# A change to a kernel

A Trainium2 kernel in raw Bass. Each change is traced through the code before it is run; then its result is given, and at the end why.

## The inputs

From the reference program:

~~~python
kernel_name = 'mk_lm_tower_d1_tok_ids1024_r4_e086c0'
~~~

The reference program's inputs, by name, type and shape:

~~~text
x: int32 [4, 2048]
L0_tok_emb_0: float32 [5000, 256]
L0_tok_proj_0: float32 [256, 256]
L0_tok_emb_1: float32 [5000, 64]
L0_tok_proj_1: float32 [256, 64]
L0_tok_emb_2: float32 [15000, 16]
L0_tok_proj_2: float32 [256, 16]
L0_tok_emb_3: float32 [7000, 4]
L0_tok_proj_3: float32 [256, 4]
L0_attn_Wq: float32 [256, 256]
L0_attn_Wk: float32 [256, 256]
L0_attn_Wv: float32 [256, 256]
L0_attn_Wo: float32 [256, 256]
L0_attn_fmq_w: float32 [32, 32]
L0_attn_fmq_b: float32 [32]
L0_attn_fmk_w: float32 [32, 32]
L0_attn_fmk_b: float32 [32]
L0_attn_rms_w: float32 [32]
L0_ffn_router_prob: float32 [4, 512, 4]
L0_ffn_norm_w: float32 [256]
L0_ffn_norm_b: float32 [256]
L0_ffn_q_w: float32 [256, 256]
L0_ffn_q_b: float32 [256]
L0_ffn_k_w: float32 [256, 256]
L0_ffn_k_b: float32 [256]
L0_ffn_v_w: float32 [256, 256]
L0_ffn_v_b: float32 [256]
L0_ffn_o_w: float32 [256, 256]
L0_ffn_o_b: float32 [256]
~~~

## The kernel

This version passes the check below. Parts that the changes do not touch are left out, as marked.

~~~python
import concourse.bass as bass
from concourse import mybir
from contextlib import ExitStack
import numpy as np
F32 = mybir.dt.float32
F32R = mybir.dt.float32r
I32 = mybir.dt.int32
ALU = mybir.AluOpType
ACT = mybir.ActivationFunctionType
AX = mybir.AxisListType
P = 128
B, T, D, H, E = 4, 2048, 256, 8, 4
DH = D // H
KD = D // P
NB = T // E
TB = NB // P
CUT = [0, 5000, 10000, 25000, 32000]
# ... lines 18 to 22 left out
PAIRS = H // 2
NK = [2, 1, 1, 1]
MK = [[128, 128], [128], [64], [32]]
class Chain:
    def __init__(self, eng, sem):
        self.eng, self.sem, self.k = eng, sem, 0
    def link(self, ins):
        self.k += 1
        ins.then_inc(self.sem, 1)
        self.eng.wait_ge(self.sem, self.k)
def rsqrt(dve, chain, out, v, half):
    chain.link(dve.tensor_scalar(out.bitcast(I32), v.bitcast(I32), -0.5, float(0x5F3759DF),
                                 ALU.mult, ALU.add))
    for step in range(3):
        chain.link(dve.tensor_tensor(half, v, out, ALU.mult))
        chain.link(dve.scalar_tensor_tensor(half, half, -0.5, out, ALU.mult, ALU.mult))
        chain.link(dve.scalar_tensor_tensor(out, half, 1.5, out, ALU.add, ALU.mult))
def split_product(pe, out, left, right, first, last):
# ... lines 41 to 47 stand in the diff
            return ctx.enter_context(nc.sbuf_tensor(name, shape, dt))
        sems = {}
        def sem(name):
            if name not in sems:
                sems[name] = ctx.enter_context(nc.semaphore("s1_" + name))
            return sems[name]
        bank = [ctx.enter_context(nc.psum_tensor(f"tb{i}", [P, 512], F32)) for i in range(8)]
        ident = sb("ident", [P, P])
        mask = sb("mask", [P, 4, P])
        bq_feat = sb("bq_feat", [P, 1])
        bk_feat = sb("bk_feat", [P, 1])
# ... lines 59 to 64 stand in the diff
        member = sb("member", [P, 4, B * T // P])
        s_proj = [sb(f"s_proj{i}", [P, 3, D], F32R) for i in range(2)]
# ... lines 67 to 74 left out
        def index_block(dve, f, par):
            dve.tensor_copy(idx_blk[:, par, :, :], index[:, :, 4 * f:4 * f + 4]).then_inc(sem("indexed"), 1)
# ... lines 77 to 83 left out
        with ExitStack() as setup:
            def tmp(name, shape, dt=F32):
                return setup.enter_context(nc.sbuf_tensor(name, shape, dt))
# ... lines 87 to 97 left out
            wo_s = tmp("wo_s", [P, KD, D])
# ... lines 99 to 105 stand in the diff
                loaded_splits.append(([x[:, 0:2, :] for x in s_proj], proj_t[:, 0:2, :]))
                loaded_splits.append(([x[0:TAIL, 2, :] for x in s_proj], proj_t[0:TAIL, 2, :]))
                loaded_splits.append(([x[:, :, :] for x in s_wo], wo_s[:, :, :]))
                combined_splits = [([x[:, k, :] for x in dst], bank[2 * k + i][:, :])
                                   for k in range(KD) for i, dst in enumerate((s_wq, s_wk))]
                rows = lambda w: w.rearrange("(k p) n -> p k n", p=P)
                column = lambda v: v.rearrange("(p a) -> p a", a=1)
                @block.sync
                def _(sp):
                    sp.dma_start(tokens[:, :], a["tokens"]).then_inc(sem("tokens_loaded"), 16)
                    loads = [(wq_rows[:, :, :], rows(a["Wq"])), (wk_rows[:, :, :], rows(a["Wk"])),
                             (wv_t[:, :, :], rows(a["Wv_t"])), (fq_t[:, :, :], rows(a["q_w_t"])),
                             (fk_t[:, :, :], rows(a["k_w_t"])), (fv_t[:, :, :], rows(a["v_w_t"])),
# ... lines 119 to 125 stand in the diff
                    for dst, src in loads:
                        sp.dma_start(dst, src).then_inc(sem("loaded"), 16)
                @block.gpsimd
                def _(pool):
                    pool.memset(ident[:, :], 0.0).then_inc(sem("const"), 1)
                    pool.memset(mask[:, :, :], 1.0).then_inc(sem("const"), 1)
                    pool.wait_ge(sem("const"), 2)
                    pool.affine_select(out=ident[:, :], in_=ident[:, :], compare_op=ALU.not_equal, fill=1.0,
                                       base=0, pattern=[[-1, P]], channel_multiplier=1).then_inc(sem("const"), 1)
                    pool.affine_select(out=mask[:, :, :], in_=mask[:, :, :], compare_op=ALU.is_ge, fill=0.0,
                                       base=0, pattern=[[0, 4], [1, P]], channel_multiplier=-1)\
                        .then_inc(sem("const"), 1)
                    pool.wait_ge(sem("indexed"), 1)
                    gather(pool, 0)
                @block.scalar
                def _(act):
# ... lines 142 to 146 left out
                    for j in range(4):
                        rows32 = slice(DH * j, DH * j + DH)
                        for dst, src in ((rms_col, "rms_w"), (bq_feat, "fmq_b"), (bk_feat, "fmk_b")):
                            act.dma_start(dst[rows32, :], column(a[src])).then_inc(sem("by_head_loaded"), 16)
# ... lines 151 to 196 left out
                def _(pe):
                    pe.wait_ge(sem("negated"), 2)
                    pe.wait_ge(sem("loaded"), LOADS * 16)
                    for k in range(KD):
                        for j in range(KD):
                            pe.matmul(bank[2 * k][:, j * 256:j * 256 + 256], wq_rows[:, j, k * P:k * P + P],
                                      fm_q[:, :, :, :].rearrange("p a b c -> p (a b c)"), start=True, stop=True)
                            last = pe.matmul(bank[2 * k + 1][:, j * 256:j * 256 + 256],
                                             wk_rows[:, j, k * P:k * P + P],
                                             fm_k[:, :, :, :].rearrange("p a b c -> p (a b c)"),
                                             start=True, stop=True)
                        last.then_inc(sem("feat_w"), 1)
# ... lines 209 to 232 left out
        h1 = sb("h1", [P, TB, D])
        resid = sb("resid", [P, TB, D])
# ... lines 235 to 237 left out
        hi = sb("hi", [P, 4, NB], F32R)
        lo = sb("lo", [P, 4, NB], F32R)
        v2 = sb("v2", [P, TB, D])
        BLOCKS = B * E
# ... lines 242 to 247 stand in the diff
            old, new, far = n - 1 >= 0, n + 1 < BLOCKS, n + 2 < BLOCKS
# ... lines 249 to 284 left out
        def filled(*use):
            return sem(f"bank{turning[use] % 3}_filled"), turning[use] // 3 + 1
        def emptied(*use):
            return sem(f"bank{turning[use] % 3}_emptied"), turning[use] // 3 + 1
        with nc.Block() as block:
            @block.gpsimd
            def _(pool):
# ... lines 292 to 302 stand in the diff
                    gather(pool, f % 2)
# ... lines 304 to 311 left out
            @block.sync
            def _(sp):
                for n in range(BLOCKS):
# ... lines 315 to 321 stand in the diff
                        sp.dma_start(scr["hi"][row, :, cols], hi[:, j, :].bitcast(F32)).then_inc(sem("hi_stored"), 16)
                        sp.wait_ge(*emptied("qk", n, j))
                        sp.dma_start(scr["lo"][row, :, cols], lo[:, j, :].bitcast(F32)).then_inc(sem("lo_stored"), 16)
                    for half in range(2):
                        sp.wait_ge(*emptied("v2", n, half))
# ... lines 327 to 333 stand in the diff
            @block.tensor
            def _(pe):
                def claim(*use):
                    i = turning[use]
                    if i >= 3:
                        pe.wait_ge(sem(f"bank{i % 3}_emptied"), i // 3)
                    return bank[i % 3]
                def fill(mm, *use):
                    mm.then_inc(filled(*use)[0], 1)
# ... lines 343 to 484 left out
                def values(n):
                    e = n % E
                    for half in range(2):
                        out = claim("v2", n, half)
                        for tile in (2 * half, 2 * half + 1):
                            for k, m in enumerate(MK[e]):
                                mm = split_product(pe, out[:, (tile % 2) * D:(tile % 2) * D + D],
                                                   [x[0:m, k, tile * P:tile * P + P] for x in xn_t],
                                                   [x[0:m, k, :] for x in s_fv], k == 0, k == NK[e] - 1)
                        fill(mm, "v2", n, half)
# ... lines 495 to 703 left out
            def _(dve):
# ... lines 705 to 794 left out
                        dve.wait_ge(sem("resid_ready"), n)
# ... lines 796 to 818 left out
                def values(n):
                    if n:
                        dve.wait_ge(sem("v2_stored"), 32 * n)
                    for half in range(2):
                        dve.wait_ge(*filled("v2", n, half))
                        dve.tensor_tensor(v2[:, 2 * half:2 * half + 2, :],
                                          bank_of("v2", n, half)[:, :].rearrange("p (a b) -> p a b", a=2),
                                          fv_b[:, :].unsqueeze(1).broadcast_to([P, 2, D]), ALU.add)\
                            .then_inc(emptied("v2", n, half)[0], 1)
# ... lines 828 to 886 left out
                first_stats()
# ... lines 888 to 925 stand in the diff
        return [(ahead, i % NMAX + a) for a in range(QB)] if ahead < TASKS else []
    seq, seq_last = [], []
    for kt in range(KT):
# ... lines 929 to 934 left out
    NU = len(seq)
# ... lines 936 to 938 left out
    ctx = ExitStack()
    with ctx:
        def sb(name, shape, dt=F32):
            return ctx.enter_context(nc.sbuf_tensor(name, shape, dt))
        sems = {}
        def sem(name):
            if name not in sems:
                sems[name] = ctx.enter_context(nc.semaphore("s2_" + name))
            return sems[name]
        bank = [ctx.enter_context(nc.psum_tensor(f"ab{i}", [P, 512], F32)) for i in range(8)]
        max_bank, score_bank, out_bank, sum_bank = bank[0:3], bank[3:6], bank[6], bank[7]
        qs = [sb(f"qs{i}", [P, T], F32R) for i in range(3)]
        ks = [sb(f"ks{i}", [P, T], F32R) for i in range(SLOTS)]
        vs = [sb(f"vs{i}", [P, KT, DH]) for i in range(SLOTS)]
        probs = sb("probs", [P, RING, T])
        prob_sum = sb("prob_sum", [P, 2, T])
        ones = sb("ones", [P, DH])
        ident2 = sb("ident2", [P, P])
        part_max = sb("part_max", [P, 2, KT, QB])
        max_parts = sb("max_parts", [P, QB, 2])
# ... lines 959 to 981 stand in the diff
                def load_queries(g):
                    if g >= 3:
                        sp.wait_ge(sem("pv_done"), KT * (g - 2))
                    for j, (b, h, e) in enumerate(tasks[g]):
                        row, cols = 4 * b + 2 * (h // 4), slice(DH * (h % 4), DH * (h % 4) + DH)
                        for n, part in enumerate(("hi", "hi", "lo")):
# ... lines 988 to 1009 stand in the diff
                    sp.dma_start(qs[g % 3][ROWS:NEG, r * 512:r * 512 + 512].bitcast(F32),
                                 neg_rows[:, r, :].bitcast(F32))\
# ... lines 1012 to 1019 stand in the diff
                    load_heads(g + 2, g - 1)
# ... lines 1021 to 1050 stand in the diff
                        p = max(p for p in range(NMAX) if p % 3 == i)
# ... lines 1052 to 1065 stand in the diff
                    mm.then_inc(sem("sum_done"), 1)
                def sem_base(g):
                    return QB + NU * g
                def values(g, kt):
# ... lines 1070 to 1092 stand in the diff
                        i = order.index(unit)
                        if i >= 3:
# ... lines 1095 to 1098 left out
                    for kt in range(KT):
                        made = max_units(g, kt)
                        for j in range(QB):
                            if kt == 0 and j == 0:
                                if g == 0:
                                    pe.wait_ge(sem("unit_emptied"), QB)
                                pe.wait_ge(sem("rows_loaded"), 48 * (g + 1))
# ... lines 1106 to 1112 stand in the diff
                            if i < len(order) and order[i][0] == "maxima":
                                maxima(g + 1, order[i][1], through(order[i]))
                            if made:
# ... lines 1116 to 1128 stand in the diff
                        r = i // KT - 1
# ... lines 1130 to 1140 stand in the diff
                    act.wait_ge(sem("unit_done"), count)
                    act.copy(neg_rows[:, r, :], src[0:8, 0:P]).then_inc(sem("unit_emptied"), 1)
                def copy_out(g):
                    act.wait_ge(sem("pv_done"), KT * (g + 1))
# ... lines 1145 to 1151 stand in the diff
                        if unit == ("scores", 1, 0) and g:
                            copy_out(g - 1)
                        if unit == ("scores", INVERT_AT + 1, 2) and g:
                            spread(g - 1)
                        count = QB + NU * g + i + 1
                        if unit[0] == "maxima":
                            maxima_rows(score_bank[i % 3], unit[1], count)
# ... lines 1159 to 1175 stand in the diff
                    turn(g)
                copy_out(TASKS - 1)
                spread(TASKS - 1)
            @block.gpsimd
            def _(pool):
# ... lines 1181 to 1202 stand in the diff
            @block.vector
            def _(dve):
                def reduce_unit(g, i):
                    qt, j = i // QB, i % QB
# ... lines 1207 to 1210 left out
                    if i % KT == KT - 1:
                        dve.wait_ge(sem("max_reduced"), NMAX * g + i + 1)
                        part = part_max[:, r % 2, QB * r:QB * r + QB, :]
                        whole, rounded = max_parts[:, :, 0], max_parts[:, :, 1].bitcast(F32R)
                        dve.tensor_reduce(neg[:, r % 2, 0, :].bitcast(F32R), part, AX.X, ALU.max, negate=True)
                        dve.tensor_reduce(whole, part, AX.X, ALU.max, negate=True).then_inc(sem("row_max"), 1)
                        dve.tensor_reduce(rounded, part, AX.X, ALU.max).then_inc(sem("row_max"), 1)
                        dve.wait_ge(sem("row_max"), 2 * (QB * g + r) + 2)
                        dve.tensor_reduce(neg[:, r % 2, 1, :], max_parts[:, :, :], AX.X, ALU.add)\
# ... lines 1220 to 1236 stand in the diff
                            back(g - 1)
                    if g:
                        dve.wait_ge(sem("out_ready"), g)
                for i in range(NMAX + QB * LEAD):
                    reduce_unit(i // NMAX, i % NMAX)
                for g in range(TASKS):
# ... lines 1243 to 1349 stand in the diff
    scr = {
        "hi": scratch("scr_hi", (B * 2 * 2, P, T)),
# ... lines 1352 to 1364 stand in the diff
    "proj_0_t": "L0_tok_proj_0", "proj_1_t": "L0_tok_proj_1", "proj_2_t": "L0_tok_proj_2",
# ... lines 1366 to 1392 left out
~~~

## The check

Each version is built for the chip and then run in the instruction-level simulator with its race detector on. The run must end, and the outputs must be finite and agree with the reference within bounds. A version can fail by a data race, a semaphore race, a deadlock, NaN or inf, wrong values, a read of memory that it has not written, or a refusal by the build. The simulator fills memory that was never written with NaN and refuses most reads of bytes that still belong to an earlier tile.

## Change 1, to the kernel above

~~~diff
--- before.py
+++ after.py
@@ -41,7 +41,7 @@
     pe.matmul(out, left[0], right[0], start=first, stop=False)
     pe.matmul(out, left[0], right[1], start=False, stop=False)
     return pe.matmul(out, left[1], right[0], start=False, stop=last)
-def token_stage(nc, a, scr):
+def token_stage(nc, a, scr, out):
     ctx = ExitStack()
     with ctx:
         def sb(name, shape, dt=F32):
@@ -59,6 +59,7 @@
         fq_b = sb("fq_b", [P, KD])
         fk_b = sb("fk_b", [P, KD])
         fv_b = sb("fv_b", [P, D])
+        fo_b = sb("fo_b", [P, D])
         nw = sb("nw", [P, KD])
         nb = sb("nb", [P, KD])
         index = sb("index", [P, 4, B * T // P], I32)
@@ -99,7 +100,7 @@
             fq_t = tmp("fq_t", [P, KD, D])
             fk_t = tmp("fk_t", [P, KD, D])
             fv_t = tmp("fv_t", [P, KD, D])
-            LOADS = 20
+            LOADS = 21
             with nc.Block() as block:
                 loaded_splits = [([x[:, :, :] for x in dst], src[:, :, :]) for dst, src in (
                     (s_wv, wv_t), (s_fq, fq_t), (s_fk, fk_t), (s_fv, fv_t))]
@@ -119,7 +120,8 @@
                              (wo_t[:, :, :], rows(a["Wo_t"])),
                              (proj_t[:, 0:2, :], rows(a["proj_0_t"])), (proj_t[0:64, 2, :], a["proj_1_t"]),
                              (proj_t[64:80, 2, :], a["proj_2_t"]), (proj_t[80:84, 2, :], a["proj_3_t"]),
-                             (fv_b[:, :], a["v_b"].rearrange("(a n) -> a n", a=1).broadcast_to([P, D]))]
+                             (fv_b[:, :], a["v_b"].rearrange("(a n) -> a n", a=1).broadcast_to([P, D])),
+                             (fo_b[:, :], a["o_b"].rearrange("(a n) -> a n", a=1).broadcast_to([P, D]))]
                     for dst, src in [(fq_b, "q_b"), (fk_b, "k_b"), (nw, "norm_w"), (nb, "norm_b")]:
                         loads += [(dst[:, k:k + 1], column(a[src][k * P:(k + 1) * P])) for k in range(KD)]
                     assert len(loads) == LOADS
@@ -242,6 +244,9 @@
         QK = [[0, 1, 2, 3] if e == 0 else [0, 2, 3] for e in range(E)]
         def qk_before(n):
             return sum(len(QK[i % E]) for i in range(n))
+        def resid_before(n):
+            return sum(1 if i % E == 0 else 2 for i in range(n))
+        rows_out = out.rearrange("b (e t p) d -> b e p t d", e=E, p=P)
         def tiles_before(n):
             return sum(NK[i % E] for i in range(n))
         def bank_order(n):
@@ -292,11 +297,16 @@
                 def residual(n):
                     pool.wait_ge(sem("x2_stats"), n + 1)
                     if n:
-                        pool.wait_ge(sem("resid_stored"), 16 * n)
+                        pool.wait_ge(sem("resid_stored"), 16 * resid_before(n))
                     for tile in range(TB):
                         ins = pool.tensor_scalar(resid[:, tile, :], h1[:, tile, :], res_scale[:, tile:tile + 1],
                                                  shift_2[:, 0, tile:tile + 1], ALU.mult, ALU.add)
-                    ins.then_inc(sem("resid_ready"), 1)
+                    ins.then_inc(sem("resid_made"), 1)
+                    pool.wait_ge(sem("resid_made"), n + 1)
+                    m = D >> n % E
+                    pool.tensor_tensor(resid[:, :, 0:m], resid[:, :, 0:m],
+                                       fo_b[:, 0:m].unsqueeze(1).broadcast_to([P, TB, m]), ALU.add)\
+                        .then_inc(sem("resid_ready"), 1)
                 def next_gather(f):
                     pool.wait_ge(sem("indexed"), f + 1)
                     pool.wait_ge(*filled("emb_t", f - 2, 2))
@@ -315,7 +325,10 @@
                     b, e = n // E, n % E
                     cols = slice(e * NB, e * NB + NB)
                     sp.wait_ge(sem("resid_ready"), n + 1)
-                    sp.dma_start(scr["resid"][n, :, :, :], resid[:, :, :]).then_inc(sem("resid_stored"), 16)
+                    m = D >> e
+                    sp.dma_start(scr["resid"][n, :, :, 0:m], resid[:, :, 0:m]).then_inc(sem("resid_stored"), 16)
+                    if e:
+                        sp.dma_start(rows_out[b, e, :, :, m:D], resid[:, :, m:D]).then_inc(sem("resid_stored"), 16)
                     for i, j in enumerate(QK[e]):
                         row = 4 * b + 2 * (j % 2) + j // 2
                         sp.wait_ge(sem("hi_ready"), qk_before(n) + i + 1)
@@ -327,7 +340,7 @@
                     for k in range(KD):
                         sp.dma_start(scr["v"][8 * b + 4 * k + e, :, :, :], v2[:, :, k * P:k * P + P])\
                             .then_inc(sem("v2_stored"), 16)
-                sp.wait_ge(sem("resid_stored"), 16 * BLOCKS)
+                sp.wait_ge(sem("resid_stored"), 16 * resid_before(BLOCKS))
                 sp.wait_ge(sem("hi_stored"), 16 * qk_before(BLOCKS))
                 sp.wait_ge(sem("lo_stored"), 16 * qk_before(BLOCKS))
                 sp.wait_ge(sem("v2_stored"), 32 * BLOCKS)
@@ -888,38 +901,72 @@
                 first_normed(1)
                 for n in range(BLOCKS + 1):
                     turn(n)
-def attention_stage(nc, a, scr, prefetch):
+def attention_stage(nc, a, scr, out):
     KT = T // P
     QB = T // 512
     SCALE = float(D) ** -0.5
     RING = 8
-    BY_PE = [9, 11, 12, 14, 15]
-    BY_POOL = [k for k in range(KT) if k not in BY_PE]
-    NADD = len(BY_POOL) - 1
     NMAX = KT * QB
     LEAD = 2
-    SLOTS = 7
-    TOTAL_AT, INVERT_AT, BACK_AT, OUT_AFTER = 3, 4, 6, 4
+    SLOTS = 8
+    TOTAL_AT, INVERT_AT, BACK_AT, OUT_AFTER, PROJECT_AT = 2, 3, 5, 3, 8
     ROWS = 3 * DH
     NEG = ROWS + 2
-    second = [(b, 1, e) for b in range(B) for e in range(3)]
+    def four(b, h, e):
+        return [(b, h + i, e) for i in range(4)]
+    LATE = B - 1
+    fill_up = [(LATE, 0, 2), (LATE, 1, 2), (LATE, 0, 3)]
     tasks = []
-    for b in range(B):
-        tasks.append([(b, 0, e) for e in range(E)])
-        tasks.append([(b, h, e) for h in (2, 3) for e in range(2)])
-        tasks.append([(b, h, 0) for h in range(4, H)])
-        if b:
-            tasks.append(second[4 * b - 4:4 * b])
+    for b in range(LATE):
+        tasks += [four(b, 0, 0), four(b, 0, 1), [(b, 0, 2), (b, 1, 2), (b, 0, 3), fill_up[b]], four(b, 4, 0)]
+    tasks += [four(LATE, 4, 0), four(LATE, 0, 0), four(LATE, 0, 1)]
     assert sorted(x for task in tasks for x in task) == \
         sorted((b, h, e) for b in range(B) for e in range(E) for h in range(H >> e))
     TASKS = len(tasks)
-    heads, load_of = [], []
+    def by_pe(g):
+        return [11, 12, 13, 14, 15] if g < TASKS - 1 else [7, 9, 11, 12, 13, 14, 15]
+    def by_pool(g):
+        return [kt for kt in range(KT) if kt not in by_pe(g)]
+    NADD = len(by_pool(0)) - 1
+    loads, load_of = [], []
     for g, task in enumerate(tasks):
-        mine = sorted({(b, h) for b, h, e in task})
-        load_of.append([len(heads) + mine.index((b, h)) for b, h, e in task])
-        heads += [(g, b, h) for b, h in mine]
-    slot_of = [[m % SLOTS for m in loads] for loads in load_of]
-    round_of = [[m // SLOTS + 1 for m in loads] for loads in load_of]
+        mine = []
+        for b, h, e in task:
+            have = [m for m, (g0, g1, b1, h1) in enumerate(loads) if (b1, h1) == (b, h) and g1 >= g - 1]
+            if have:
+                loads[have[0]] = (loads[have[0]][0], g, b, h)
+            else:
+                have = [len(loads)]
+                loads.append((g, g, b, h))
+            mine.append(have[0])
+        load_of.append(mine)
+    slot, after = [], []
+    for m, (g0, g1, b, h) in enumerate(loads):
+        if m < SLOTS:
+            slot.append(m)
+            after.append(None)
+        else:
+            last = {slot[i]: i for i in range(m)}
+            oldest = min(last.values(), key=lambda i: (loads[i][1], i))
+            assert loads[oldest][1] < g0
+            slot.append(slot[oldest])
+            after.append(loads[oldest][1])
+    round_of = [slot[:m + 1].count(slot[m]) for m in range(len(loads))]
+    def projection(g):
+        b, h, e = tasks[g][0]
+        if e == 0:
+            return [[("res0", (b, 0), tiles, slice(0, P), ("whole", h // 4), D)] for tiles in ((0, 1), (2, 3))]
+        tiles = (0, 1, 2, 3)
+        if e == 1:
+            return [[("res1", (b, 1), tiles, slice(0, P), ("whole", 0), D // 2)]]
+        lb, lh, le = tasks[g][3]
+        return [[("res2", (b, 2), tiles, slice(0, 2 * DH), ("whole", 0), D // 4),
+                 ("res3", (b, 3), tiles, slice(2 * DH, 3 * DH), ("again", 0), D // 8)],
+                [(f"late{le}", (lb, le), tiles, slice(3 * DH, 4 * DH), ("again", lh), D >> le)]]
+    units_before = [sum(len(projection(i)) for i in range(g)) for g in range(TASKS + 1)]
+    done_in = {part[1]: g for g in range(TASKS) for unit in projection(g) for part in unit}
+    begun_in = {part[1]: g for g in reversed(range(TASKS)) for unit in projection(g) for part in unit}
+    name_of = {part[1]: part[0] for g in range(TASKS) for unit in projection(g) for part in unit}
     def max_units(g, kt):
         i = QB * (kt + LEAD)
         ahead = g + 1 + i // NMAX
@@ -959,23 +1006,18 @@
         neg = sb("neg", [P, 2, 2, QB])
         neg_rows = sb("neg_rows", [8, QB, P], F32R)
         o_raw = sb("o_raw", [P, 512])
-        sums_t = sb("sums_t", [P, 512])
+        wide = sb("wide", [P, 512])
         inv = sb("inv", [P, 512 // DH])
-        inv_wide = sb("inv_wide", [P, 512 // DH, DH])
         inv_rows = sb("inv_rows", [P, 512])
         o_out = sb("o_out", [P, 512])
-        with nc.Block() as block:
-            @block.vector
-            def _(dve):
-                dve.memset(ones[:, :], 1.0)
-                for k in ks:
-                    dve.memset(k[ROWS:NEG, :].bitcast(F32), 1.0)
-            @block.gpsimd
-            def _(pool):
-                pool.memset(ident2[:, :], 0.0).then_inc(sem("zero"), 1)
-                pool.wait_ge(sem("zero"), 1)
-                pool.affine_select(out=ident2[:, :], in_=ident2[:, :], compare_op=ALU.not_equal, fill=1.0,
-                                   base=0, pattern=[[-1, P]], channel_multiplier=1)
+        w_t = sb("ow_t", [P, KD, D])
+        w_again = sb("ow_again", [P, 2, 2 * DH])
+        res = {f"res{e}": sb(f"res{e}", [P, TB, D >> e]) for e in range(E)}
+        res.update({f"late{e}": sb(f"late{e}", [P, TB, D >> e]) for e in (2, 3)})
+        rows_out = out.rearrange("b (e t p) d -> b e p t d", e=E, p=P)
+        def residual(part):
+            name, block, tiles = part[0:3]
+            return res[name][:, tiles[0]:tiles[-1] + 1, :]
         with nc.Block() as block:
             @block.sync
             def _(sp):
@@ -988,22 +1030,33 @@
                             sp.dma_start(qs[g % 3][DH * n:DH * n + DH, j * 512:j * 512 + 512].bitcast(F32),
                                          scr[part][row, cols, e * NB:e * NB + NB]).then_inc(sem(f"q_loaded{g % 3}"), 16)
                 def load_head(m):
-                    g, b, h = heads[m]
-                    slot = m % SLOTS
-                    if m >= SLOTS:
-                        sp.wait_ge(sem("pv_done"), KT * (heads[m - SLOTS][0] + 1))
+                    g0, g1, b, h = loads[m]
+                    if after[m] is not None:
+                        sp.wait_ge(sem("pv_done"), KT * (after[m] + 1))
                     row, cols = 4 * b + 2 * (h // 4) + 1, slice(DH * (h % 4), DH * (h % 4) + DH)
                     for n, part in enumerate(("hi", "lo", "hi")):
-                        sp.dma_start(ks[slot][DH * n:DH * n + DH, :].bitcast(F32), scr[part][row, cols, :])\
-                            .then_inc(sem(f"k_loaded{slot}"), 16)
+                        sp.dma_start(ks[slot[m]][DH * n:DH * n + DH, :].bitcast(F32), scr[part][row, cols, :])\
+                            .then_inc(sem(f"k_loaded{slot[m]}"), 16)
                     for e in range(E):
-                        sp.dma_start(vs[slot][:, TB * e:TB * e + TB, :],
-                                     scr["v"][8 * b + 4 * (h // 4) + e, :, :, cols]).then_inc(sem(f"v_loaded{slot}"), 16)
+                        sp.dma_start(vs[slot[m]][:, TB * e:TB * e + TB, :],
+                                     scr["v"][8 * b + 4 * (h // 4) + e, :, :, cols])\
+                            .then_inc(sem(f"v_loaded{slot[m]}"), 16)
+                def load_residuals(g):
+                    for block in sorted(block for block in begun_in if begun_in[block] == g):
+                        name, (b, e) = name_of[block], block
+                        before = [other for other in done_in if name_of[other] == name and done_in[other] < g]
+                        if before:
+                            sp.wait_ge(sem(name + "_stored"), 16 * len(before))
+                        sp.dma_start(res[name][:, :, :], scr["resid"][4 * b + e, :, :, 0:D >> e])\
+                            .then_inc(sem(name + "_loaded"), 16)
                 def store(g):
-                    sp.wait_ge(sem("out_ready"), g + 1)
-                    for j, (b, h, e) in enumerate(tasks[g]):
-                        sp.dma_start(scr["attn"][8 * b + 4 * (h // 4) + e, DH * (h % 4):DH * (h % 4) + DH, :],
-                                     o_out[DH * j:DH * j + DH, :]).then_inc(sem("out_stored"), 16)
+                    done = sorted(block for block in done_in if done_in[block] == g)
+                    if done:
+                        sp.wait_ge(sem("projected_added"), units_before[g + 1])
+                    for b, e in done:
+                        name = name_of[b, e]
+                        sp.dma_start(rows_out[b, e, :, :, 0:D >> e], res[name][:, :, :])\
+                            .then_inc(sem(name + "_stored"), 16)
                 def maxima(g, r):
                     sp.wait_ge(sem("unit_emptied"), r + 1 if g == 0 else
                                QB + NU * (g - 1) + seq.index(("maxima", r)) + 1)
@@ -1012,8 +1065,8 @@
                         .then_inc(sem("rows_loaded" if r < QB - 1 else "last_rows_loaded"), 16)
                 made = [0]
                 def load_heads(goal, done):
-                    while made[0] < len(heads) and heads[made[0]][0] <= goal and \
-                            (made[0] < SLOTS or heads[made[0] - SLOTS][0] <= done):
+                    while made[0] < len(loads) and loads[made[0]][0] <= goal and \
+                            (after[made[0]] is None or after[made[0]] <= done):
                         load_head(made[0])
                         made[0] += 1
                 def turn(g):
@@ -1021,30 +1074,38 @@
                     if g and g + 2 < TASKS:
                         load_queries(g + 2)
                     for r in range(QB):
-                        if r == QB // 2 and g:
-                            store(g - 1)
+                        if r == QB // 2 and g >= 2:
+                            store(g - 2)
+                        if r == QB // 2:
+                            load_residuals(g)
                         if g + 1 < TASKS:
                             maxima(g + 1, r)
-                load_queries(0)
                 load_heads(0, -1)
                 load_queries(1)
                 load_heads(1, -1)
                 load_queries(2)
                 load_heads(2, -1)
+                sp.dma_start(w_t[:, :, :], a["o_w_t"].rearrange("(k p) n -> p k n", p=P)).then_inc(sem("w_loaded"), 16)
+                for h, q in ((0, 2), (0, 3), (1, 3)):
+                    sp.dma_start(w_again[DH * q:DH * q + DH, h, :], a["o_w_t"][DH * h:DH * h + DH, 0:2 * DH])\
+                        .then_inc(sem("w_loaded"), 16)
                 for r in range(QB):
                     maxima(0, r)
                 for g in range(TASKS):
                     turn(g)
-                prefetch(sp)
+                store(TASKS - 2)
                 store(TASKS - 1)
-                sp.wait_ge(sem("out_stored"), 16 * QB * TASKS)
+                for name in res:
+                    sp.wait_ge(sem(name + "_stored"), 16 * sum(name_of[block] == name for block in name_of))
             @block.tensor
             def _(pe):
                 def max_unit(g, i):
-                    if i == 0:
-                        pe.wait_ge(sem(f"q_loaded{g % 3}"), 192 * (g // 3 + 1))
+                    if g == 0 and i % KT == 0:
+                        pe.wait_ge(sem(f"first_q_loaded{i // KT}"), 48)
+                    elif i == 0:
+                        pe.wait_ge(sem(f"q_loaded{g % 3}"), 192 * (g // 3 + (g % 3 > 0)))
                     if i % KT == 0:
-                        pe.wait_ge(sem(f"k_loaded{slot_of[g][i // KT]}"), 48 * round_of[g][i // KT])
+                        pe.wait_ge(sem(f"k_loaded{slot[load_of[g][i // KT]]}"), 48 * round_of[load_of[g][i // KT]])
                     if i >= 3:
                         pe.wait_ge(sem("max_reduced"), NMAX * g + i - 2)
                     elif g:
@@ -1052,14 +1113,14 @@
                         pe.wait_ge(sem("max_reduced"), NMAX * (g - 1) + p + 1)
                     qt, j = i // QB, i % QB
                     pe.matmul(max_bank[i % 3][:, :], qs[g % 3][0:ROWS, qt * P:qt * P + P],
-                              ks[slot_of[g][qt // QB]][0:ROWS, j * 512:j * 512 + 512], start=True, stop=True)\
+                              ks[slot[load_of[g][qt // QB]]][0:ROWS, j * 512:j * 512 + 512], start=True, stop=True)\
                         .then_inc(sem("max_done"), 1)
                 def maxima(g, r, out):
                     pe.wait_ge(sem("neg_ready"), QB * g + r + 1)
                     pe.transpose(out[0:8, 0:P], neg[:, r % 2].rearrange("p a q -> p (a q)"),
                                  ident2[:, :]).then_inc(sem("unit_done"), 1)
                 def total(g):
-                    pe.wait_ge(sem("pool_added"), NADD * (g + 1))
+                    pe.wait_ge(sem("pool_added"), NADD * g + len(by_pool(g)) - 1)
                     for j in range(QB):
                         mm = pe.matmul(sum_bank[DH * j:DH * j + DH, :], ones[:, :],
                                        prob_sum[:, g % 2, j * 512:j * 512 + 512], start=False, stop=True)
@@ -1070,23 +1131,39 @@
                     s = (seq_last if g == TASKS - 1 else seq).index(("scores", kt, QB - 1))
                     pe.wait_ge(sem("unit_emptied"), sem_base(g) + s + 1)
                     if kt == 0:
-                        for slot, n in sorted(set(zip(slot_of[g], round_of[g]))):
-                            pe.wait_ge(sem(f"v_loaded{slot}"), 64 * n)
+                        for m in sorted(set(load_of[g])):
+                            pe.wait_ge(sem(f"v_loaded{slot[m]}"), 64 * round_of[m])
                         if g:
                             pe.wait_ge(sem("o_copied"), g)
                     for j in range(QB):
-                        mm = pe.matmul(out_bank[DH * j:DH * j + DH, :], vs[slot_of[g][j]][:, kt, :],
+                        mm = pe.matmul(out_bank[DH * j:DH * j + DH, :], vs[slot[load_of[g][j]]][:, kt, :],
                                        probs[:, kt % RING, j * 512:j * 512 + 512],
                                        start=(kt == 0), stop=(kt == KT - 1))
                     mm.then_inc(sem("pv_done"), 1)
                 def sums(g, kt):
-                    if kt == BY_PE[0] and g:
+                    if kt == by_pe(g)[0] and g:
                         pe.wait_ge(sem("sum_read"), g)
+                        if g < TASKS - 1:
+                            pe.wait_ge(sem("projected_added"), units_before[g])
                     for j in range(QB):
                         mm = pe.matmul(sum_bank[DH * j:DH * j + DH, :], ones[:, :],
                                        probs[:, kt % RING, j * 512:j * 512 + 512],
-                                       start=(kt == BY_PE[0]), stop=False)
+                                       start=(kt == by_pe(g)[0]), stop=False)
                     mm.then_inc(sem("tile_summed"), 1)
+                def project(g, u, out):
+                    pe.wait_ge(sem("out_ready"), g + 1)
+                    if g == 0 and u == 0:
+                        pe.wait_ge(sem("w_loaded"), 64)
+                    if units_before[g] + u:
+                        pe.wait_ge(sem("projected_added"), units_before[g] + u)
+                    at = 0
+                    for name, block, tiles, rows, (kind, i), m in projection(g)[u]:
+                        w = w_t[rows, i, 0:m] if kind == "whole" else w_again[rows, i, 0:m]
+                        for tile in tiles:
+                            mm = pe.matmul(out[:, at:at + m], o_out[rows, tile * P:tile * P + P], w,
+                                           start=True, stop=True)
+                            at += m
+                    mm.then_inc(sem("projected"), 1)
                 def turn(g):
                     order = seq_last if g == TASKS - 1 else seq
                     def through(unit):
@@ -1106,7 +1183,7 @@
                             if kt == 0 and j == QB - 1:
                                 pe.wait_ge(sem("last_rows_loaded"), 16 * (g + 1))
                             out = through(("scores", kt, j))
-                            pe.matmul(out[:, :], ks[slot_of[g][j]][0:NEG, kt * P:kt * P + P],
+                            pe.matmul(out[:, :], ks[slot[load_of[g][j]]][0:NEG, kt * P:kt * P + P],
                                       qs[g % 3][0:NEG, j * 512:j * 512 + 512], start=True, stop=True)\
                                 .then_inc(sem("unit_done"), 1)
                             i = order.index(("scores", kt, j)) + 1
@@ -1116,13 +1193,18 @@
                                 max_unit(*made[j])
                         if kt >= 1:
                             values(g, kt - 1)
-                            if kt - 1 in BY_PE:
+                            if kt - 1 in by_pe(g):
                                 sums(g, kt - 1)
                         elif g:
                             values(g - 1, KT - 1)
                             sums(g - 1, KT - 1)
                         if kt == TOTAL_AT and g:
                             total(g - 1)
+                        if g and 0 <= kt - PROJECT_AT < len(projection(g - 1)):
+                            if kt == PROJECT_AT:
+                                pe.wait_ge(sem("sum_read"), g)
+                            project(g - 1, kt - PROJECT_AT, sum_bank if g < TASKS - 1 else max_bank[0])
+                pe.wait_ge(sem("ident_made"), 1)
                 for i in range(NMAX + QB * LEAD):
                     max_unit(i // NMAX, i % NMAX)
                     if i % KT == QB - 1 and i > KT:
@@ -1130,11 +1212,14 @@
                         if r == QB - 1:
                             pe.wait_ge(sem("unit_emptied"), 1)
                         maxima(0, r, score_bank[(NU - QB + r) % 3])
+                pe.wait_ge(sem("ones_made"), 1 + SLOTS)
                 for g in range(TASKS):
                     turn(g)
                 values(TASKS - 1, KT - 1)
                 sums(TASKS - 1, KT - 1)
                 total(TASKS - 1)
+                for u in range(len(projection(TASKS - 1))):
+                    project(TASKS - 1, u, max_bank[0])
             @block.scalar
             def _(act):
                 def maxima_rows(src, r, count):
@@ -1145,7 +1230,7 @@
                     act.copy(o_raw[:, :], out_bank[:, :]).then_inc(sem("o_copied"), 1)
                 def spread(g):
                     act.wait_ge(sem("inv_ready"), g + 1)
-                    act.copy(inv_wide[:, :, :], inv[:, :].unsqueeze(2).broadcast_to([P, 512 // DH, DH]))\
+                    act.copy(wide[:, :].rearrange("p (a b) -> p a b", b=DH), inv[:, :].unsqueeze(2).broadcast_to([P, 512 // DH, DH]))\
                         .then_inc(sem("inv_spread"), 1)
                 def turn(g):
                     for i, unit in enumerate(seq_last if g == TASKS - 1 else seq):
@@ -1159,17 +1244,19 @@
                             continue
                         kt, j = unit[1], unit[2]
                         old = (kt - RING) % KT
-                        if j == 0 and old in BY_POOL:
-                            adds = max(BY_POOL.index(old), 1)
-                            if kt >= RING:
-                                act.wait_ge(sem("pool_added"), NADD * g + adds)
-                            elif g:
-                                act.wait_ge(sem("pool_added"), NADD * (g - 1) + adds)
+                        of = g if kt >= RING else g - 1
+                        if j == 0 and of >= 0 and old in by_pool(of):
+                            act.wait_ge(sem("pool_added"), NADD * of + max(by_pool(of).index(old), 1))
                         act.wait_ge(sem("unit_done"), count)
                         act.activation(probs[:, kt % RING, j * 512:j * 512 + 512], score_bank[i % 3][:, :],
                                        ACT.Exp, scale=SCALE).then_inc(sem("unit_emptied"), 1)
                     if g:
                         act.wait_ge(sem("out_ready"), g)
+                for j, (b, h, e) in enumerate(tasks[0]):
+                    row, cols = 4 * b + 2 * (h // 4), slice(DH * (h % 4), DH * (h % 4) + DH)
+                    for n, part in enumerate(("hi", "hi", "lo")):
+                        act.dma_start(qs[0][DH * n:DH * n + DH, j * 512:j * 512 + 512].bitcast(F32),
+                                      scr[part][row, cols, e * NB:e * NB + NB]).then_inc(sem(f"first_q_loaded{j}"), 16)
                 for r in range(QB):
                     maxima_rows(score_bank[(NU - QB + r) % 3], r, r + 1)
                 for g in range(TASKS):
@@ -1181,22 +1268,30 @@
                 def normalise(g):
                     pool.wait_ge(sem("o_copied"), g + 1)
                     pool.wait_ge(sem("inv_back"), g + 1)
+                    if g:
+                        pool.wait_ge(sem("projected"), units_before[g])
                     pool.tensor_tensor(o_out[:, :], o_raw[:, :], inv_rows[:, :], ALU.mult)\
                         .then_inc(sem("out_ready"), 1)
                 def turn(g):
                     acc = prob_sum[:, g % 2, :]
-                    for n in range(1, len(BY_POOL)):
-                        kt = BY_POOL[n]
+                    for n in range(1, len(by_pool(g))):
+                        kt = by_pool(g)[n]
                         s = (seq_last if g == TASKS - 1 else seq).index(("scores", kt, QB - 1))
                         pool.wait_ge(sem("unit_emptied"), QB + NU * g + s + 1)
-                        other = probs[:, BY_POOL[0] % RING, :] if n == 1 else acc
+                        other = probs[:, by_pool(g)[0] % RING, :] if n == 1 else acc
                         pool.tensor_tensor(acc, other, probs[:, kt % RING, :], ALU.add)\
                             .then_inc(sem("pool_added"), 1)
                         if n == OUT_AFTER and g:
                             normalise(g - 1)
                         pool.wait_ge(sem("pool_added"), NADD * g + n)
-                    if g:
-                        pool.wait_ge(sem("out_stored"), 16 * QB * g)
+                pool.memset(ident2[:, :], 0.0).then_inc(sem("zero"), 1)
+                pool.wait_ge(sem("zero"), 1)
+                pool.affine_select(out=ident2[:, :], in_=ident2[:, :], compare_op=ALU.not_equal, fill=1.0,
+                                   base=0, pattern=[[-1, P]], channel_multiplier=1).then_inc(sem("ident_made"), 1)
+                pool.wait_ge(sem("ident_made"), 1)
+                for i, rows in enumerate([ones[:, :]] + [k[ROWS:NEG, :].bitcast(F32) for k in ks]):
+                    pool.memset(rows, 1.0).then_inc(sem("ones_made"), 1)
+                    pool.wait_ge(sem("ones_made"), i + 1)
                 for g in range(TASKS):
                     turn(g)
                 normalise(TASKS - 1)
@@ -1220,17 +1315,33 @@
                             .then_inc(sem("neg_ready"), 1)
                 def invert(g):
                     dve.wait_ge(sem("sum_done"), g + 1)
-                    dve.transpose(sums_t[:, :], sum_bank[:, :]).then_inc(sem("sum_read"), 1)
+                    dve.transpose(wide[:, :], sum_bank[:, :]).then_inc(sem("sum_read"), 1)
                     dve.wait_ge(sem("sum_read"), g + 1)
-                    dve.reciprocal(inv[:, :], sums_t[:, 0:512:DH]).then_inc(sem("inv_ready"), 1)
+                    dve.reciprocal(inv[:, :], wide[:, 0:512:DH]).then_inc(sem("inv_ready"), 1)
                 def back(g):
                     dve.wait_ge(sem("inv_spread"), g + 1)
-                    dve.transpose(inv_rows[:, :], inv_wide[:, :, :].rearrange("p a b -> p (a b)"))\
+                    dve.transpose(inv_rows[:, :], wide[:, :])\
                         .then_inc(sem("inv_back"), 1)
+                def project(g, u, src):
+                    n = units_before[g] + u
+                    dve.wait_ge(sem("projected"), n + 1)
+                    if n:
+                        dve.wait_ge(sem("projected_added"), n)
+                    at = 0
+                    for part in projection(g)[u]:
+                        name, block, tiles, m = part[0], part[1], part[2], part[5]
+                        dve.wait_ge(sem(name + "_loaded"), 16 * sum(
+                            name_of[other] == name and begun_in[other] <= begun_in[block] for other in name_of))
+                        wide_m = src[:, at:at + len(tiles) * m].rearrange("p (t m) -> p t m", m=m)
+                        ins = dve.tensor_tensor(residual(part), wide_m, residual(part), ALU.add)
+                        at += len(tiles) * m
+                    ins.then_inc(sem("projected_added"), 1)
                 def turn(g):
                     for kt in range(KT):
                         for of, i in max_units(g, kt):
                             reduce_unit(of, i)
+                        if g and 0 <= kt - PROJECT_AT < len(projection(g - 1)):
+                            project(g - 1, kt - PROJECT_AT, sum_bank if g < TASKS - 1 else max_bank[0])
                         if kt == INVERT_AT and g:
                             invert(g - 1)
                         if kt == BACK_AT and g:
@@ -1243,107 +1354,8 @@
                     turn(g)
                 invert(TASKS - 1)
                 back(TASKS - 1)
-class OutputBuffers:
-    def __init__(self, nc, ctx, a, scr):
-        self.a, self.scr = a, scr
-        self.w_t = ctx.enter_context(nc.sbuf_tensor("ow_t", [P, KD, D], F32))
-        self.bias = ctx.enter_context(nc.sbuf_tensor("o_bias", [P, D], F32))
-        self.res = [[ctx.enter_context(nc.sbuf_tensor(f"res0{e}", [P, TB, D], F32)) for e in range(E)]]
-        self.weights = ctx.enter_context(nc.semaphore("s3_weights"))
-        self.res_loaded = [[ctx.enter_context(nc.semaphore(f"s3_res_loaded{i}{e}")) for e in range(E)]
-                           for i in range(2)]
-    def load_residual(self, eng, b, i, e):
-        eng.dma_start(self.res[i][e][:, :, :], self.scr["resid"][bass.ds(4 * b + e, 1)]
-                      .rearrange("a p t d -> (a p) t d")).then_inc(self.res_loaded[i][e], 16)
-    def prefetch(self, eng):
-        eng.dma_start(self.w_t[:, :, :], self.a["o_w_t"].rearrange("(k p) n -> p k n", p=P))\
-            .then_inc(self.weights, 16)
-        eng.dma_start(self.bias[:, :], self.a["o_b"].rearrange("(a n) -> a n", a=1).broadcast_to([P, D]))\
-            .then_inc(self.weights, 16)
-        for e in range(E):
-            self.load_residual(eng, 0, 0, e)
-def output_stage(nc, scr, out, early):
-    ctx = ExitStack()
-    with ctx:
-        def sb(name, shape, dt=F32):
-            return ctx.enter_context(nc.sbuf_tensor(name, shape, dt))
-        sems = {}
-        def sem(name):
-            if name not in sems:
-                sems[name] = ctx.enter_context(nc.semaphore("s3_" + name))
-            return sems[name]
-        bank = [ctx.enter_context(nc.psum_tensor(f"ob{i}", [P, 2, D], F32)) for i in range(8)]
-        w_t, bias, res = early.w_t, early.bias, early.res
-        res.append([sb(f"res1{e}", [P, TB, D]) for e in range(E)])
-        attn = [[sb(f"attn{j}{e}", [P, NK[e], NB]) for e in range(E)] for j in range(2)]
-        rows = out.rearrange("b (e t p) d -> (b e) p t d", e=E, p=P)
-        with nc.Block() as block:
-            @block.sync
-            def _(sp):
-                def load(b, j, e):
-                    for k, m in enumerate(MK[e]):
-                        sp.dma_start(attn[j][e][0:m, k, :], scr["attn"][bass.ds(8 * b + 4 * k + e, 1), 0:m, :]
-                                     .rearrange("a d q -> (a d) q")).then_inc(sem(f"attn_loaded{j}{e}"), 16)
-                for j in range(2):
-                    for e in range(E):
-                        load(j, j, e)
-                        if j:
-                            early.load_residual(sp, j, j, e)
-                with sp.Fori(1, B // 2) as i:
-                    for j in range(2):
-                        for e in range(E):
-                            sp.wait_ge(sem(f"stored{j}{e}"), 16 * i)
-                            load(2 * i + j, j, e)
-                            early.load_residual(sp, 2 * i + j, j, e)
-            @block.scalar
-            def _(act):
-                with act.Fori(0, B // 2) as i:
-                    for j in range(2):
-                        for e in range(E):
-                            n = 8 * i + 4 * j + e
-                            act.wait_ge(sem("sum_ready"), n + 1)
-                            act.dma_start(rows[bass.ds(n, 1)].rearrange("a p t d -> (a p) t d"),
-                                          res[j][e][:, :, :]).then_inc(sem(f"stored{j}{e}"), 16)
-                for j in range(2):
-                    for e in range(E):
-                        act.wait_ge(sem(f"stored{j}{e}"), 16 * B // 2)
-            @block.tensor
-            def _(pe):
-                pe.wait_ge(early.weights, 32)
-                def batch(i, j, first):
-                    for e in range(E):
-                        m = D >> e
-                        pe.wait_ge(sem(f"attn_loaded{j}{e}"), 16 * NK[e] * (i + 1))
-                        if not first:
-                            pe.wait_ge(sem("sum_ready"), 8 * i + 4 * j + e - 3)
-                        for tile in range(TB):
-                            for k, mk in enumerate(MK[e]):
-                                mm = pe.matmul(bank[2 * e + tile // 2][:, tile % 2, 0:m],
-                                               attn[j][e][0:mk, k, tile * P:tile * P + P], w_t[0:mk, k, 0:m],
-                                               start=(k == 0), stop=(k == NK[e] - 1))
-                        mm.then_inc(sem("proj_done"), 1)
-                batch(0, 0, True)
-                batch(0, 1, False)
-                with pe.Fori(1, B // 2) as i:
-                    batch(i, 0, False)
-                    batch(i, 1, False)
-            @block.vector
-            def _(dve):
-                dve.wait_ge(early.weights, 32)
-                with dve.Fori(0, B // 2) as i:
-                    for j in range(2):
-                        for e in range(E):
-                            n, m = 8 * i + 4 * j + e, D >> e
-                            dve.wait_ge(early.res_loaded[j][e], 16 * (i + 1))
-                            dve.tensor_tensor(res[j][e][:, :, 0:m], res[j][e][:, :, 0:m],
-                                              bias[:, 0:m].unsqueeze(1).broadcast_to([P, TB, m]), ALU.add)\
-                                .then_inc(sem("biased"), 1)
-                            dve.wait_ge(sem("biased"), n + 1)
-                            dve.wait_ge(sem("proj_done"), n + 1)
-                            for half in range(2):
-                                x = res[j][e][:, 2 * half:2 * half + 2, 0:m]
-                                ins = dve.tensor_tensor(x, bank[2 * e + half][:, :, 0:m], x, ALU.add)
-                            ins.then_inc(sem("sum_ready"), 1)
+                for u in range(len(projection(TASKS - 1))):
+                    project(TASKS - 1, u, max_bank[0])
 def build(nc, a, out):
     def scratch(name, shape):
         return nc.dram_tensor(name, shape, F32, kind="Internal").ap()
@@ -1352,13 +1364,9 @@
         "lo": scratch("scr_lo", (B * 2 * 2, P, T)),
         "v": scratch("scr_v", (B * 2 * E, P, TB, P)),
         "resid": scratch("scr_resid", (B * E, P, TB, D)),
-        "attn": scratch("scr_attn", (B * 2 * E, P, NB)),
     }
-    token_stage(nc, a, scr)
-    with ExitStack() as ctx:
-        early = OutputBuffers(nc, ctx, a, scr)
-        attention_stage(nc, a, scr, early.prefetch)
-        output_stage(nc, scr, out, early)
+    token_stage(nc, a, scr, out)
+    attention_stage(nc, a, scr, out)
 _ARRAYS = {
     "tokens": None,
     "emb_0": "L0_tok_emb_0", "emb_1": "L0_tok_emb_1", "emb_2": "L0_tok_emb_2", "emb_3": "L0_tok_emb_3",
~~~

### Trace

1. Hunks in order.
- `token_stage` gains `out`, `fo_b` ([P, 256], 1 KiB per partition) and one load, with `LOADS` 20→21.
- `resid_before` and `rows_out` are new. The Pool residual becomes two steps (`resid_made`, then the bias add with `resid_ready`). The store is split into `scr["resid"]` columns 0:m and `out` columns m:D.
- The attention stage gets 15 tasks, 8 K/V slots, `by_pe(g)`, `loads/slot/after`, and `projection`, `done_in`, `begun_in`, `name_of`.
- SBUF: `wide` replaces `sums_t`/`inv_wide`; `w_t`, `w_again`, `res0..3`, `late2/3` are new. The setup block moves to Pool with `ident_made`, `ones_made`.
- SP: `load_residuals`, and `store` now writes `out`, called as `store(g - 2)`. Task 0 queries move to the ACT queue (`first_q_loaded`).
- PE and DVE: `project` through `sum_bank` or `max_bank[0]`, with `projected` and `projected_added`.
- `OutputBuffers`, `output_stage` and `scr["attn"]` are removed.

2. Token stage. `resid_before(n)` counts 1 for e=0 and 2 otherwise; stores per block match (`if e:`). At n=1 Pool waits for 16, at n=4 for 16·7=112; at the end SP waits for 16·28. The bias add waits on `resid_made` n+1 before reading `resid`. `fo_b` is covered by PE's setup wait on `LOADS * 16`, before the setup block ends. Closed.

3. Does attention SBUF fit? Bytes per partition: `qs` 24576, `ks` 65536, `vs` 16384, `probs` 65536, `prob_sum` 16384, together 188416. `ones` 128, `ident2` 512, `part_max` 512, `max_parts` 32, `neg` 64, `neg_rows` 2048, `o_raw`/`wide`/`inv_rows`/`o_out` 8192, `inv` 64: 199968. `w_t` 2048 and `w_again` 512: 202528. Residual tiles 4096+2048+1024+512+1024+512=9216: 211744. The Trainium skill's SBUF page gives about 208 KiB usable, 212992 bytes. It fits by roughly 1 KiB.

4. Task list. For b=0: g0=heads 0-3 e0, g1=heads 0-3 e1, g2=(0,0,2),(0,1,2),(0,0,3),(3,0,2), g3=heads 4-7 e0. b=1 takes g4-g7, b=2 takes g8-g11, b=3 takes g12-g14. All 60 triples appear, so the assertion holds.

5. Head slots. Loads 0-3 are heads (0,0..3); g1 reuses them. Load 4 is (3,0); loads 5-8 are (0,4..7). Load 8 replaces load 2, whose last task is 1, and `load_heads(4, 1)` in turn 2 issues it after `pv_done` 32. PE reaches `values(1, 15)` at turn 2 kt=0 without needing load 8, which task 3 first needs at max unit 48 (turn 2, kt=10). Loads 10-12 have `after` 2 and go in turn 3 after `pv_done` 48; task 4 needs load 10 at unit 16, in turn 3 kt=2. No cycle here.

6. Query waits. `q_loaded0` is first incremented by `load_queries(3)`, and PE waits for 192·(1+0). Task 1 waits for 192·(0+1). Task 0 uses four private semaphores at 48 each, three DMAs each. Closed.

7. Setup on Pool: `ones_made` reaches 1+8=9, and PE waits for `1 + SLOTS` before `turn(0)`. `ident_made` is awaited before the first `transpose`. Closed.

8. `wide`: DVE transposes into it, then `reciprocal` reads it and signals `inv_ready`. ACT writes it after that, and `back` reads it after `inv_spread`. The next `invert` is ordered after `back` through Pool: `normalise` waits for `inv_back` and raises `out_ready`, for which DVE waits at the end of its turn. Closed.

9. Projection operands. Columns used: 2·256=512, 4·128=512, 4·64+4·32=384, and at most 256 for late, so each fits one bank. `w_again[64:96,0]`, `[96:128,0]` and `[96:128,1]` hold weight rows 0:32, 0:32 and 32:64, as the parts ask. PE writes `sum_bank` at kt=8 after `sum_read`; `sums(g, 11)` at kt=12 waits for `projected_added`. For the last task PE uses `max_bank[0]`, whose final max reads precede the `neg_ready` values PE already waited on.

10. Row tiles: in g2's first unit, `o_out[0:64]` and then `o_out[64:96]` write one bank with no wait between them. The skill's PSUM page states that different row tiles may not access one bank at once, with the measurement being for tiles of one tiling mode. Here the heights are 64 and 32. This is a possible PSUM conflict in turn 3, not settled by the skill.

11. Pool/ACT ring: `by_pool(g)` is 0..10 for g<14, so `NADD`=10. `total(g)` waits for 10g+10; the last task has nine members and waits for 140+8. Pool issues exactly that many adds. Closed.

12. SP residual loads and stores. Is the store that frees `res0` issued before the load that waits on it?
`projection(0)` and `projection(3)` both name `("res0", (0, 0), ...)`. `done_in` keeps the later task: `done_in[(0,0)]`=3. `begun_in` iterates reversed and keeps the earlier: 0. For (1,0), begun is 4 and done is 7.
SP `turn(g)` at r=2 runs `store(g - 2)` and then `load_residuals(g)`:
- turn 0: loads (0,0), no wait.
- turn 2: `store(0)`; no block has `done_in`=0, so nothing is stored.
- turn 3: `store(1)` stores (0,1), raising `res1_stored`.
- turn 4: `store(2)` stores (0,2) and (0,3). Then `load_residuals(4)` has block (1,0), name `res0`. `before` = [(0,0)], because 3 < 4. It executes `sp.wait_ge(sem("res0_stored"), 16)`.
`res0_stored` is incremented only in `store` for a `res0` block. The first such call is `store(3)`, in SP's `turn(5)`, behind this wait on the same queue. The semaphore is 0 and no other engine raises it.

13. Do the other names share this? `res1` is done in 1 and reloaded in 5, with its store in turn 3. `res2`/`res3` are done in 2 and reloaded in 6, with their store in turn 4. Both are fine. Only `res0`, with adjacent tasks 3→4, 7→8 and 11→12, waits on a store one turn later.

14. Consequence: SP never issues `maxima(5, 2)` or any later DMA, nor `store(3)`. PE stops at task 5's row waits, and ACT, DVE and Pool stop behind it.

15. Weighing. The certain fault is SP waiting in turn 4 for `res0_stored` ≥ 16, which its own later instruction alone can supply; it holds on every schedule. The row-tile pair of step 10 comes one turn earlier but is only possible. The forecast is a hang.

Verdict before the run: it deadlocks (chance of passing: 2 in 100).

### Result

The version deadlocked.

~~~text
DeadlockException: Deadlock detected!
simulate(): machine quiescent with 23 timeline(s) still parked — deadlock:
  core 0 I-12752: parked on SemWait { wait: SyncWait { sync_type: semaphore, id: 182, ant_name: Some("s2_res0_stored"), wait_mode: sem_ge_imm, wait_value: Some(16), wait_reg: None }, receive_overhead_ns: 0 }
  core 0 I-15270: parked on SemWait { wait: SyncWait { sync_type: semaphore, id: 163, ant_name: Some("s2_rows_loaded"), wait_mode: sem_ge_imm, wait_value: Some(288), wait_reg: None }, receive_overhead_ns: 12 }
  core 0 I-19879: parked on SemWait { wait: SyncWait { sync_type: semaphore, id: 192, ant_name: Some("s2_unit_done"), wait_mode: sem_ge_imm, wait_value: Some(345), wait_reg: None }, receive_overhead_ns: 8 }
  core 0 I-21584: parked on SemWait { wait: SyncWait { sync_type: semaphore, id: 162, ant_name: Some("s2_unit_emptied"), wait_mode: sem_ge_imm, wait_value: Some(352), wait_reg: None }, receive_overhead_ns: 35 }
  core 0 I-22909: parked on SemWait { wait: SyncWait { sync_type: semaphore, id: 188, ant_name: Some("s2_max_done"), wait_mode: sem_ge_imm, wait_value: Some(393), wait_reg: None }, receive_overhead_ns: 7 }
[cut]
~~~

## Trying a fix

Step 12 found it: SP is the timeline parked on `s2_res0_stored` at 16, in `load_residuals(4)`, ahead of its own `store(3)`. A repair must issue that store first; a second `res0` needs 4096 bytes against roughly 1 KiB free, so the loads move one turn later.

~~~diff
--- before.py
+++ after.py
@@ -1074,9 +1074,9 @@
                     if g and g + 2 < TASKS:
                         load_queries(g + 2)
+                    if g >= 2:
+                        store(g - 2)
+                    if g:
+                        load_residuals(g - 1)
                     for r in range(QB):
-                        if r == QB // 2 and g >= 2:
-                            store(g - 2)
-                        if r == QB // 2:
-                            load_residuals(g)
                         if g + 1 < TASKS:
                             maxima(g + 1, r)
@@ -1094,4 +1094,5 @@
                 for g in range(TASKS):
                     turn(g)
+                load_residuals(TASKS - 1)
                 store(TASKS - 2)
                 store(TASKS - 1)
~~~

Turn 5 now issues `store(3)` before `load_residuals(4)`; turns 9 and 13 follow suit. That store needs only turn 4's projections, and DVE first needs the load at kt 8. Placing both before the `maxima` loop avoids any wait on its rows. Task 14's load follows the loop, before PE and DVE finish with it. The main risk is a fault in turns 5 to 14, never simulated yet, or the row tiles of step 10. Chance of passing: 85 in 100.

The patched version deadlocked.

~~~text
DeadlockException: Deadlock detected!
simulate(): machine quiescent with 18 timeline(s) still parked — deadlock:
  core 0 I-13066: parked on SemWait { wait: SyncWait { sync_type: semaphore, id: 162, ant_name: Some("s2_unit_emptied"), wait_mode: sem_ge_imm, wait_value: Some(816), wait_reg: None }, receive_overhead_ns: 0 }
  core 0 I-18000: parked on SemWait { wait: SyncWait { sync_type: semaphore, id: 169, ant_name: Some("s2_k_loaded7"), wait_mode: sem_ge_imm, wait_value: Some(192), wait_reg: None }, receive_overhead_ns: 12 }
  core 0 I-20924: parked on SemWait { wait: SyncWait { sync_type: semaphore, id: 192, ant_name: Some("s2_unit_done"), wait_mode: sem_ge_imm, wait_value: Some(813), wait_reg: None }, receive_overhead_ns: 8 }
  core 0 I-20926: parked on DeviceAcquire { device: Engine { engine: Activation, component: WAIT_STAGE }, role: OTHER, parts: DeviceParts { mask: 65535, mode: 0 } }
[cut]
~~~

### A second try, on top of the first

The first fault is gone: no printed wait names `res0_stored`, and the run reached turn 11; the message is cut. PE now waits for `k_loaded7` at 192 = 48·4, the fourth load in slot 7. By the `slot` loop those are loads 7, 15, 23 and 31; load 31 is (3,0) for task 13 and has `after` 11. `max_units(11, 14)` starts task 13, but load 31 needs `pv_done` 192, which PE raises in turn 12. SP's 816 is likely `maxima(12, 3)` behind that unit. Tasks 11 and 12 fill eight slots, and the tail of `tasks` makes task 13 need a ninth. A repair must keep such a trio within eight: running heads 0 to 3 as tasks 12 and 13 does so, without SBUF for another slot.

~~~diff
--- before.py
+++ after.py
@@ -920,5 +920,5 @@
     for b in range(LATE):
         tasks += [four(b, 0, 0), four(b, 0, 1), [(b, 0, 2), (b, 1, 2), (b, 0, 3), fill_up[b]], four(b, 4, 0)]
-    tasks += [four(LATE, 4, 0), four(LATE, 0, 0), four(LATE, 0, 1)]
+    tasks += [four(LATE, 0, 0), four(LATE, 0, 1), four(LATE, 4, 0)]
     assert sorted(x for task in tasks for x in task) == \
         sorted((b, h, e) for b in range(B) for e in range(E) for h in range(H >> e))
~~~

Task 13 now shares task 12's loads 27 to 30. Loads 31 to 34 serve task 14, follow `pv_done` 192 early in turn 12, and are first needed at that turn's kt 14. Block (3,0) now begins in task 12 and ends in 14; `begun_in`, `done_in` and `units_before` follow. `project(13)` has one unit and `project(14)` two, serialised in `max_bank[0]`. The remaining risk is the unsimulated tail, or a fault seen only in the values. Chance of passing: 86 in 100.

The patched version passed the check.

The run confirms the pass in the simulator, not on a chip, and bears out both causes: the first edit removed the `res0` cycle, the second the slot cycle. Both deadlocks are cured. Every residual load now stands about half a turn later in SP's queue, though only `res0` needed it. `assert loads[oldest][1] < g0` stays too weak: it accepted the old task order. The row-tile pair of step 10 is unchanged.

## Why change 1 failed

Two rules decide. A reload queued on SP must not wait for a store that stands behind it on the same queue; before the change ACT issued the output stores, so SP's wait had another queue to raise it. And the distinct heads of two neighbouring tasks plus the first head of the next must fit in `SLOTS`; the earlier task list needed at most seven of its seven. A chip would hang too: no sequencer reaches an increment queued behind its own wait.

The trace in hindsight. Step 12 decided the first deadlock, and step 14 follows from it. Step 5 is incomplete: it closes at loads 10-12, so the slot cycle at load 31 was missed; the run of the first try showed it. The row-tile pair of step 10 drew no report: the failing runs executed it in turn 3 and stopped in later turns without reporting it, and the patched version keeps the pair and passed the simulator, which settles nothing about the chip. The deciding steps did not rest on left-out lines; only the second try's reading of SP's 816 does, since `seq` is filled in lines 929 to 934.

To carry over. When a change reuses a buffer across adjacent tasks, check at the smallest task distance that no load's wait stands ahead, on the same queue, of the store that satisfies it. Carry slot recycling through to the last tasks, where the task pattern changes.
